# A change to a kernel

A Trainium2 kernel in raw Bass. Each change is traced through the code before it is run; then its result is given, and at the end why.

## The inputs

From the reference program:

~~~python
kernel_name = 'mk_perceiver_d2_seqx_r4_6875f8'
~~~

The reference program's inputs, by name, type and shape:

~~~text
x: float32 [2, 256, 256]
ctx_1024: float32 [2, 4096, 256]
L0_xattn_Wq: float32 [256, 512]
L0_xattn_Wk: float32 [256, 512]
L0_xattn_Wv: float32 [256, 512]
L0_xattn_Wo: float32 [512, 256]
L0_xattn_bo: float32 [256]
L0_attn_wq: float32 [256, 256]
L0_attn_wk: float32 [256, 256]
L0_attn_wv: float32 [256, 256]
L0_attn_wgq: float32 [256, 128]
L0_attn_wgk: float32 [256, 128]
L0_attn_wgv: float32 [256, 128]
L0_attn_r_out_w: float32 [128, 256]
L0_attn_gate_local_w: float32 [16, 16]
L0_attn_gate_remote_w: float32 [16, 16]
L0_attn_w_out: float32 [256, 256]
L0_ffn_gate_w: float32 [256, 8]
L0_ffn_w1: float32 [8, 256, 1024]
L0_ffn_b1: float32 [8, 1024]
L0_ffn_w2: float32 [8, 1024, 256]
L0_ffn_b2: float32 [8, 256]
L1_xattn_wq: float32 [256, 256]
L1_xattn_bq: float32 [256]
L1_xattn_wk: float32 [256, 256]
L1_xattn_bk: float32 [256]
L1_xattn_wv: float32 [256, 256]
L1_xattn_bv: float32 [256]
L1_xattn_wo: float32 [256, 256]
L1_xattn_bo: float32 [256]
L1_attn_w: float32 [256]
L1_attn_u: float32 [256]
L1_attn_mix_k: float32 [256]
L1_attn_mix_v: float32 [256]
L1_attn_mix_r: float32 [256]
L1_attn_Wk: float32 [256, 256]
L1_attn_Wv: float32 [256, 256]
L1_attn_Wr: float32 [256, 256]
L1_attn_Wo: float32 [256, 256]
L1_ffn_Wr: float32 [8, 256]
L1_ffn_W1: float32 [8, 256, 1024]
L1_ffn_W2: float32 [8, 1024, 256]
~~~

## The kernel

This version passes the check below. Parts that the changes do not touch are left out, as marked.

~~~python
import numpy as np
import concourse.bass as bass
from concourse import mybir
from contextlib import ExitStack
F32 = mybir.dt.float32
BF16 = mybir.dt.bfloat16
F32R = mybir.dt.float32r
U32 = mybir.dt.uint32
ALU = mybir.AluOpType
ACT = mybir.ActivationFunctionType
AX = mybir.AxisListType
B, S, D = 2, 256, 256
# ... lines 13 to 15 left out
CHUNK = 512
NCH = CTX // CHUNK
KT = CHUNK // 128
# ... lines 19 to 22 left out
UNITS = 4
CHUNKS = UNITS * NCH
LAG = NCH + 1
STEPS = CHUNKS + LAG
HPU0, HPU1 = 4, 8
TURNED = CHUNKS // 2
VRING = 10
ERING = LAG + 1
# ... lines 31 to 36 left out
def is_turned(g):
    return 0 <= g < CHUNKS and g // NCH % 2 == 0
def turned_up_to(g):
    return sum(is_turned(n) for n in range(g + 1))
def perceiver(nc, ins, out):
    ctx = ExitStack()
    with ctx:
# ... lines 44 to 63 left out
        def at(name, start, shape, dt=F32):
            return nc.alloc_sbuf_tensor_at(name, [128, *shape], dt, offset=base + 4 * start)
        arena = at("arena", 0, [20480])[:]
        q_hi, q_hh, q_lm = (at(f"q_{part}", 20480 + 4096 * n, [16, S], F32R) for n, part in enumerate(("hi", "hh", "lm")))
        c_hi, c_lo = (at(f"c_{part}", 32768 + 1024 * n, [2, CHUNK], F32R) for n, part in enumerate(("hi", "lo")))
        w_split = at("w_split", 34816, [4, 1024], F32R)
        wk_hi, wk_lo, wv_hi, wv_lo = (w_split[:, n, :].rearrange("p (f n) -> p f n", f=2) for n in range(4))
# ... lines 71 to 74 left out
        xn, xnT = P[:, 0, :].rearrange("p (t d) -> p t d", t=TT), P[:, 1, :].rearrange("p (f t) -> p f t", f=2)
        k0 = at("k0", 0, [LAG, HPU0, CHUNK], F32R)
        v0 = at("v0", 18432, [LAG, KT, 256])
        w0 = at("w0", 27648, [HPU0, CHUNK], F32R)
# ... lines 79 to 84 stand in the diff
        raw0 = at("raw0", 15360, [3, 2, 512])
        oT0 = qT
        wout0 = at("wout0", 34816, [4, D])
        c1 = [(at("c_hi1", 38912, [2, CHUNK], F32R), at("c_lo1", 43008, [2, CHUNK], F32R)), (c_hi, c_lo)]
        ef1 = at("ef1", 0, [ERING, 2, CHUNK], F32R)
        v1 = at("v1", 10240, [VRING, KT, 16, 17])
        st1 = at("st1", 21120, [4, CHUNK], F32R)
# ... lines 92 to 104 left out
        split_ctx = nc.dram_tensor("split_ctx", (B, NCH, 2, 128, 2 * CHUNK), F32).ap()
        bank = [ctx.enter_context(nc.psum_tensor(f"bank{i}", [128, 512], F32)) for i in (0, 1)]
        score = [ctx.enter_context(nc.psum_tensor(f"score{i}", [128, 1024], F32)) for i in range(2)]
# ... lines 108 to 115 left out
        set0 = phase("set0", "wk wv wq w0 whl qp q wo op res bias")
# ... lines 117 to 122 left out
            def n(self, key, count):
                return count + self.base[key]
# ... lines 125 to 133 left out
        CROSS = "ctx tr ch cl cw cr0 cr1 kp kh kl vp v ms red m mt mr md qh qs ql s p av st0 st1 st2 st3 acc accd d dc rd o ob"
        total0 = dict(ctx=16 * TURNED, tr=2 * TURNED, ch=2 * TURNED, cl=2 * TURNED, cw=32 * TURNED, cr0=16 * TURNED, cr1=16 * TURNED, kp=2 * CHUNKS, kh=2 * CHUNKS, kl=2 * CHUNKS,
                      vp=2 * CHUNKS, v=2 * CHUNKS, ms=8 * CHUNKS, red=8 * CHUNKS, m=UNITS, mt=UNITS, mr=UNITS, md=16 * UNITS,
                      qh=8 * UNITS, qs=0, ql=4 * UNITS, s=4 * CHUNKS, p=4 * CHUNKS, av=2 * CHUNKS, acc=6 * CHUNKS - 4, accd=2 * CHUNKS + 4,
                      st0=16 * CHUNKS, st1=16 * CHUNKS, st2=16 * CHUNKS, st3=16 * CHUNKS, d=UNITS, dc=UNITS - 1, rd=UNITS + 1, o=UNITS + 1, ob=UNITS)
        cross_sems = phase("x", CROSS)
        a0 = Phase(cross_sems, {k: 0 for k in total0})
        a1 = Phase(cross_sems, total0)
# ... lines 142 to 151 stand in the diff
        def query_bank1(j):
            return score[0][:, 0:S] if j == 0 else mix[:, 0:S]
        def query_bank(j):
            return score[1][:, 512 * j:512 * j + S] if j < 2 else mix[:, 0:S]
        def values1(u, i):
# ... lines 157 to 162 stand in the diff
            if t // NCH % 2 == 0:
                return [(), (0, 1), (), (2, 3, 4, 5), (), (), (), ()], (4, 6), 3
            return [(), (0, 1), (), (2, 3), (4, 5), (), (), ()], (5, 7), 4
        def done0(t, use):
            kind, n = use[0], int(use[1:] or 0)
            if kind == "d":
                return ("dc", (t - LAG) // NCH) if t > LAG and (t - LAG) % NCH == 0 else None
            if kind == "m":
                return ("red", 8 * (t - 1) + n + 1) if LAG <= t <= CHUNKS else None
            if kind == "t":
                return ("cl", 2 * half_index(t + 1) + n + 1) if is_turned(t + 1) else None
            return ({"k": "kl", "v": "v"}[kind], 2 * t + n + 1) if 0 <= t < CHUNKS else None
        def done1(t, use):
            kind, n = use[0], int(use[1:])
            if kind == "m":
                return ("red", 16 * (t - 1) + n + 1) if LAG <= t <= CHUNKS else None
            if not 0 <= t < CHUNKS:
                return None
            if kind == "v":
# ... lines 182 to 190 stand in the diff
            return 0 if t >= LAG else {"k0": 0, "v0": 1, "v1": 2}[use]
        def bank_of(a, t, use):
            return ring[place_of(a, t, use)]
        def freed(a, t, use):
            place, done = place_of(a, t, use), done0 if a is a0 else done1
            earlier = uses_of(a, t)[:uses_of(a, t).index(use)]
# ... lines 197 to 255 left out
        cm = once("cm", dict(a0="sp", a1="sp", b0="sp", b1="sp", h="pe", g="act", y="pe", yc="dve"), "lp t ex c xh xl pa pw pm pmc tr trc s res iota wr")
# ... lines 257 to 288 left out
        rw_y, rw_x = (at(f"rw_{k}", 3072 * n, [3, 2, B, S]) for n, k in enumerate("yx"))
        rw_e, rw_d, rw_Bc, rw_sr, rw_bv, rw_A, rw_A2, rw_B2, rw_num, rw_den, rw_out = (
            at(f"rw_{k}", 6144 + 1024 * n, [2, B, S]) for n, k in enumerate("e d Bc sr bv A A2 B2 num den out".split()))
        rw_o, rw_p, rw_q = (at(f"rw_{k}", 17408 + 1032 * n, [2, B, S + 1]) for n, k in enumerate("o p q".split()))
# ... lines 293 to 309 left out
        before = P[:, 3, 0:128]
        @program.sync
        def _(sp):
# ... lines 313 to 316 left out
            def cross0():
                a = a0
# ... lines 319 to 321 left out
                        sp.wait_ge(a["tr"], a.n("tr", 2 * half_index(g)))
                    sp.dma_start(c_in[:], chunks[half_index(g)]).then_inc(a["ctx"], 16)
                def store_split(g):
# ... lines 325 to 337 stand in the diff
                        sp.wait_ge(a["kl"], a.n("kl", 2 * g + 2))
                    if g:
                        sp.wait_ge(a["s"], a.n("s", 4 * (g - 1) + h + 1))
                    sp.dma_start(w0[0:64, h, :].bitcast(F32), k0[rows, g % LAG, h, :].bitcast(F32)).then_inc(a[f"st{h}"], 16)
                context(0)
                for n, w in ((1, "Wk"), (0, "Wq"), (2, "Wv")):
                    sp.dma_start(raw0[:, n, :, :], ins[f"L0_xattn_{w}"].rearrange("(f p) n -> p f n", p=128)).then_inc(set0[w.lower()], 16)
                sp.dma_start(row[0:1, 0:D], ins["L0_xattn_bo"].rearrange("(a n) -> a n", a=1)).then_inc(set0["bias"], 16)
                context(1)
# ... lines 347 to 352 stand in the diff
                    if is_turned(t + 2):
# ... lines 354 to 360 stand in the diff
                        sp.dma_start(wout0[:], ins["L0_xattn_Wo"].rearrange("(k p) n -> p k n", p=128)).then_inc(set0["wo"], 16)
                        attention_weights()
            def load_split1(g):
                a, (u, i) = a1, divmod(g, NCH)
                if g >= 2:
                    before_u, before_i = divmod(g - 2, NCH)
                    if before_u % 2 == 0:
                        sp.wait_ge(a["vp"], a.n("vp", values1(before_u, before_i) + 2))
                    else:
                        sp.wait_ge(a["kp"], a.n("kp", g - 1))
                for part in range(2):
                    sp.dma_start(c1[g % 2][part][:].rearrange("p f n -> p (f n)").bitcast(F32), split_ctx[u // 2, i, part]).then_inc(a[f"cr{g % 2}"], 16)
            def weights1():
                for n, w in enumerate(("w", "u", "mix_k", "mix_v", "mix_r")):
                    for f in range(2):
                        sp.dma_start(rw_vec[:, n, f:f + 1], ins[f"L1_attn_{w}"][128 * f:128 * f + 128].rearrange("(p a) -> p a", a=1)).then_inc(rw["w"], 16)
                for n, w in enumerate(("wq", "wk", "wv")):
                    sp.dma_start(nat1[:, n, :, :], ins[f"L1_xattn_{w}"].rearrange("(o p) n -> p o n", p=128)).then_inc(set1["w"], 16)
                sp.dma_start(wo_nat[:], ins["L1_xattn_wo"].rearrange("(o p) n -> p o n", p=128)).then_inc(set1["w"], 16)
                sp.wait_ge(a0["cw"], a0.n("cw", 32 * TURNED))
                load_split1(0)
                sp.dma_start(row[0:1, 0:D], ins["L1_xattn_bo"].rearrange("(a n) -> a n", a=1)).then_inc(set1["bias"], 16)
                for n, w in enumerate(("bq", "bk")):
# ... lines 384 to 392 left out
            def cross1():
                stage_free(3)
                for g in range(1, CHUNKS):
                    load_split1(g)
                    if g == LAG:
                        sp.wait_ge(set1["wop"], 2)
                        for n, w in enumerate(("Wk", "Wv", "Wr", "Wo")):
                            sp.dma_start(rw_nat[:, n], ins[f"L1_attn_{w}"].rearrange("(o p) n -> p o n", p=128)).then_inc(rw["w"], 16)
            def attention_weights():
                for n, w in enumerate(("wq", "wk", "wv")):
                    sp.dma_start(la_wqkv[:, n], ins[f"L0_attn_{w}"].rearrange("(f p) n -> p f n", p=128)).then_inc(la["w"], 16)
                for n, w in enumerate(("wgq", "wgk", "wgv")):
# ... lines 405 to 410 left out
                for n, w in enumerate(("gate_local_w", "gate_remote_w")):
# ... lines 412 to 462 left out
        def _(pool):
# ... lines 464 to 517 left out
            def cross1():
# ... lines 519 to 521 left out
                pool.memset(v1[:, :, :, :, 16:17], 1.0).then_inc(set1["ones"], 1)
                pool.wait_ge(set1["ones"], 1)
                def queries(u):
                    if u >= 2:
                        pool.wait_ge(a["s"], a.n("s", 8 * NCH * (u - 1)))
                    for k in range(4):
                        pool.wait_ge(a["qh"], a.n("qh", 8 * u + 2 * k + 2))
                        for block in (0, 2):
                            if u or k or block:
                                pool.wait_ge(a["qs"], a.n("qs", 8 * u + 2 * k + block // 2))
                            pool.tensor_copy(qs1[32 * block:32 * block + 32, u % 2, 2 * k:2 * k + 2, :],
                                             masked_queries1(u)[32 * k:32 * k + 32, 2 * k:2 * k + 2, :].bitcast(F32)).then_inc(a["qs"], 1)
                    pool.wait_ge(a["qs"], a.n("qs", 8 * u + 8))
                def stage_keys(g, k):
# ... lines 536 to 540 left out
                    for block, part in ((0, 0), (1, 0), (2, 1)):
                        pool.tensor_copy(st1[32 * block:32 * block + 32, k, :], ef1[rows, g % ERING, part, :].bitcast(F32)).then_inc(a[f"st{k}"], 16)
# ... lines 543 to 551 left out
                queries(0)
                high_queries(1)
                for g in range(CHUNKS):
                    if g % NCH == 2 and g // NCH + 1 < UNITS:
                        queries(g // NCH + 1)
# ... lines 557 to 614 left out
        def _(act):
# ... lines 616 to 624 left out
            def turned(n):
                ln = LN[n]
                act.wait_ge(ln["tr"], ln.n("tr", 1))
                act.activation(xnT[:, 0, :], bank[0][:], ACT.Copy).then_inc(ln["xT"], 1)
            def layer_norm(n):
                deviation(n)
                turned(n)
            def context_high(g, f):
                a = a0
# ... lines 634 to 640 stand in the diff
                for f in range(2):
                    context_high(0, f)
                act.wait_ge(set0["wk"], 16)
                act.activation(wk_hi, raw0[:, 1, :, :], ACT.Copy).then_inc(set0["w0"], 1)
                turned(0)
                act.wait_ge(set0["wv"], 16)
                act.activation(wv_hi, raw0[:, 2, :, :], ACT.Copy).then_inc(set0["w0"], 1)
            def cross0():
                a = a0
                def weights_of(u):
                    return unit_of(u)[1]
                def scaled_queries(j):
                    b, n = divmod(j, 4)
                    act.wait_ge(set0["qp"], j + 1)
                    act.activation(qT[:, n, S * b:S * b + S], query_bank(j), ACT.Copy, scale=64 ** -0.5).then_inc(set0["q"], 1)
                def queries(u, h):
                    b, half = unit_of(u)
                    rows = slice(64 * (h % 2), 64 * (h % 2) + 64)
                    act.wait_ge(set0["q"], min(2 * u + 2, 8))
                    if u == 3 and h == 0:
                        act.wait_ge(a["s"], a.n("s", 4 * NCH))
                    for dst in (slice(0, 64), slice(64, 128)):
                        act.activation(qh0[dst, u % 3, h, :], qT[rows, 2 * half + h // 2, S * b:S * b + S], ACT.Copy).then_inc(a["qh"], 1)
# ... lines 664 to 672 left out
                def keys(g, n):
                    src = bank_of(a, g, f"k{n}")
                    act.wait_ge(a["kp"], a.n("kp", 2 * g + n + 1))
                    act.activation(k0[0:64, g % LAG, 2 * n, :], src[0:64], ACT.Copy)
                    act.activation(k0[64:128, g % LAG, 2 * n + 1, :], src[64:128], ACT.Copy).then_inc(a["kh"], 1)
                def values(g, n):
                    act.wait_ge(a["vp"], a.n("vp", 2 * g + n + 1))
                    act.activation(v0[:, g % LAG, 2 * n:2 * n + 2, :].rearrange("p k d -> p (k d)"), bank_of(a, g, f"v{n}")[:],
                                   ACT.Copy).then_inc(a["v"], 1)
                def shift_row(u):
                    if u:
                        act.wait_ge(a["md"], a.n("md", 16 * u))
                    act.wait_ge(a["mt"], a.n("mt", u + 1))
                    act.activation(shift[0:8, :], score[1][0:8, 0:128], ACT.Copy).then_inc(a["mr"], 1)
                    act.wait_ge(a["mr"], a.n("mr", u + 1))
                    act.dma_start(ql0[64:65, u % 2, :, :].rearrange("a h q -> a (h q)").bitcast(F32), shift[0:8, :].bitcast(F32)).then_inc(a["md"], 16)
                def mixed(u):
                    b, half = unit_of(u)
                    act.wait_ge(a["av"], a.n("av", 2 * NCH * (u + 1)))
                    act.activation(oT0[:, 2 * half:2 * half + 2, S * b:S * b + S], mix[:].rearrange("p (n q) -> p n q", n=2),
                                   ACT.Copy).then_inc(a["ob"], 1)
                def sums(u):
                    act.wait_ge(a["d"], a.n("d", u + 1))
                    if u:
                        act.wait_ge(a["o"], a.n("o", u))
# ... lines 698 to 709 stand in the diff
                        for h in range(HPU0):
                            weights(g, h)
                    if t < CHUNKS:
                        for n in range(2):
                            keys(t, n)
                    if 1 <= t <= 6:
                        scaled_queries(t + 1)
                    if t % NCH == 0 and 0 < t <= CHUNKS:
# ... lines 718 to 729 stand in the diff
                act.activation(shift[0:1, 0:1], ones[0:1, 0:1], ACT.Sqrt)
                for n in range(3):
                    act.wait_ge(set1["wT"], n + 1)
                    pt = score[n // 2][:, 512 * (n % 2):512 * (n % 2) + 512]
                    if n == 2:
                        act.activation(wqT1[:], pt.rearrange("p (f n) -> p f n", f=2), ACT.Copy).then_inc(set1["wTc"], 1)
                    else:
                        hi = (wk_hi, wv_hi)[n]
                        act.activation(hi[:, :, 0:256], pt.rearrange("p (f n) -> p f n", f=2), ACT.Copy).then_inc(set1["w0"], 1)
            def cross1():
# ... lines 740 to 747 left out
                def keys(g):
                    half = unit_of(g // NCH)[1]
                    act.wait_ge(a["kp"], a.n("kp", g + 1))
                    act.activation(ef1[:, g % ERING, 0, :], bank_of(a, g, "k0")[:], ACT.Identity, bias=bias[:, 2 + half:3 + half]).then_inc(a["kh"], 1)
                def values(u, i, n):
                    count = values1(u, i) + n + 1
                    act.wait_ge(a["vp"], a.n("vp", count))
                    act.activation(v1[:, (NCH * (u // 2) + i) % VRING, 2 * n:2 * n + 2, :, 0:16],
                                   bank_of(a, NCH * u + i, f"v{n}")[:].rearrange("p (k h d) -> p k h d", k=2, h=16), ACT.Copy).then_inc(a["v"], 1)
                def shift_row(u):
                    if u:
                        act.wait_ge(a["md"], a.n("md", 16 * u))
                    act.wait_ge(a["mt"], a.n("mt", u + 1))
                    act.activation(shift[0:16, :], score[1][0:16, 0:128], ACT.Copy).then_inc(a["mr"], 1)
                    act.wait_ge(a["mr"], a.n("mr", u + 1))
                    act.dma_start(qs1[96:97, u % 2, :, :].rearrange("a h q -> a (h q)").bitcast(F32), shift[0:16, :].bitcast(F32)).then_inc(a["md"], 16)
                def mixed(u):
                    b, half = unit_of(u)
                    act.wait_ge(a["av"], a.n("av", 8 * NCH * (u + 1)))
                    act.activation(oT1[:, 2 * half:2 * half + 2, S * b:S * b + S], mix[:].rearrange("p (n q) -> p n q", n=2),
                                   ACT.Copy).then_inc(a["ob"], 1)
                def sums(u):
# ... lines 770 to 772 left out
                    act.activation(den1[:], score[1][:, 0:512].rearrange("p (n q) -> p n q", n=2), ACT.Copy).then_inc(a["dc"], 1)
                for t in range(STEPS):
                    g = t - LAG
                    u, i = divmod(t, NCH)
                    if g < 0:
                        keys(t)
                        if u % 2 == 0:
                            values(u, i, 0)
                            values(u, i, 1)
                        if t in (4, 5):
                            act.wait_ge(set1["wop"], t - 3)
                            act.activation(wout1[:, 2 * (t - 4):2 * (t - 4) + 2, :], mix[:].rearrange("p (k n) -> p k n", k=2), ACT.Copy).then_inc(set1["wTc"], 1)
                        if t == NCH:
                            shift_row(0)
# ... lines 787 to 792 left out
                    for n in range(8):
                        weights(g, n)
                        if t < CHUNKS:
                            if n == slots_of(t)[2] and (i or u % 2 == 0):
                                keys(t)
                            if i and n in (5, 7) and u % 2 == 0:
                                values(u, i, n // 2 - 2)
                    if i == 0:
                        if t <= CHUNKS:
                            shift_row(u - 1)
# ... lines 803 to 806 left out
                        if t < CHUNKS and u % 2 == 0:
                            values(u, i, 0)
                            values(u, i, 1)
            def local_attention():
                act.wait_ge(la["pd"], 1)
                for f in range(2):
                    act.wait_ge(la["pj"], 2 * f + 1)
                    act.activation(la_QT[:, f, :], score[f][:, 0:TOK], ACT.Copy).then_inc(la["pa"], 1)
                    act.wait_ge(la["pj"], 2 * f + 2)
                    act.activation(la_KT[:, f, WIN:], score[f][:, TOK:2 * TOK], ACT.Copy).then_inc(la["pa"], 1)
                    act.wait_ge(la["pa"], 3 * f + 1)
                    act.activation(la_Qm[:, 4 * f, :, 0, :], la_QT[:, f, :].rearrange("p (n q) -> p n q", q=WIN), ACT.Copy, scale=la_maskq[:, 0:1]).then_inc(la["pa"], 1)
                act.wait_ge(la["pj"], 5)
                act.activation(la_GQT[:], bank[2][:], ACT.Copy).then_inc(la["pa"], 1)
                act.wait_ge(la["gp"], 1)
                act.activation(la_gate[:], bank[3][:, 384:512].rearrange("p (n w a) -> p n w a", w=2, a=PAIRS), ACT.Sigmoid).then_inc(la["ga"], 1)
                for n in range(2):
                    act.wait_ge(la["pv"], 3 + n)
                    act.activation(la_V[:, 4 + 2 * n:6 + 2 * n, :, 0:HD], bank[2 + n][:].rearrange("p (w h d) -> p w h d", w=2, d=HD), ACT.Copy).then_inc(la["pa"], 1)
                def exponentials(n):
# ... lines 827 to 830 left out
                    for k in range(PAIRS):
                        part = la_S[:, n % 3, 128 * k:128 * k + 128]
                        last = act.activation(part, part, ACT.Exp, bias=la_m[:, n % 3, k:k + 1])
                    last.then_inc(la["e"], 1)
                def turned_context(n):
# ... lines 836 to 839 left out
                    act.activation(la_cT[:, blk // 2 % 2, :, WIN * (blk % 2):WIN * (blk % 2) + WIN],
                                   bank[1][:, 128 * (blk % 2):128 * (blk % 2) + 128].rearrange("p (r q) -> p r q", r=2), ACT.Copy).then_inc(la["ctc"], 1)
                exponentials(0)
                for n in range(len(LA_UNITS)):
# ... lines 844 to 847 left out
                    for k in range(2):
                        act.wait_ge(la["tr"], 2 * n + k + 1)
                        act.activation(la_PT[:, n % 2, 512 * k:512 * k + 512], bank[2 + k][:], ACT.Copy).then_inc(la["pt"], 1)
# ... lines 851 to 853 left out
            def dense_mixture():
                def high_w1(e):
                    act.wait_ge(em["w"], em.n("w", 16 * e + 16))
                    act.wait_ge(em["h"], em.n("h", FM * e))
                    act.activation(w1_hi, w1raw, ACT.Copy).then_inc(em["w1h"], 1)
                def expert(e, last=False):
                    for m in range(FM):
# ... lines 861 to 863 left out
                        if m == 1:
                            act.wait_ge(em["w2"], em.n("w2", 16 * e + 16))
                            act.wait_ge(em["y"], em.n("y", TT * e))
                            act.activation(w2_hi, w2raw, ACT.Copy).then_inc(em["w2h"], 1)
# ... lines 868 to 878 left out
            def rwkv():
# ... lines 880 to 883 left out
                for n in range(3):
                    for f in range(2):
                        act.activation(rw_y[:, n, f, :, 1:S], xt[:, f, :, 0:S - 1], ACT.Copy, scale=rw_rest[:, n, f:f + 1]).then_inc(rw["y"], 1)
# ... lines 887 to 898 left out
            def chunk_mixture():
                act.wait_ge(LN[5]["xn"], LN[5].n("xn", TT))
                act.activation(xn_hi, xn, ACT.Copy).then_inc(cm["xh"], 1)
                act.wait_ge(cm["t"], cm.n("t", 1))
                act.activation(tw[:, 1, :], tw[:, 0, :], ACT.Exp).then_inc(cm["ex"], 1)
                for n in range(4):
                    act.wait_ge(cm["pm"], cm.n("pm", n + 1))
                    act.activation(permT[:, n // 2, 512 * (n % 2):512 * (n % 2) + 512], score[n // 2][:, 512 * (n % 2):512 * (n % 2) + 512],
                                   ACT.Copy).then_inc(cm["pmc"], 1)
# ... lines 908 to 943 left out
        def _(pe):
# ... lines 945 to 952 left out
            def turn(g, f):
                a = a0
                if f == 0:
                    pe.wait_ge(a["ctx"], a.n("ctx", 16 * half_index(g) + 16))
                dst = place_free(a, g - 1, f"t{f}")
                for k in range(KT):
                    last = nc.tensor.transpose(dst[:, 128 * k:128 * k + 128], c_in[:, k, 128 * f:128 * f + 128], ident[:])
                last.then_inc(a["tr"], 1)
            def place_free(a, t, use):
                before_it = freed(a, t, use)
                if before_it:
                    pe.wait_ge(a[before_it[0]], a.n(*before_it))
                return bank_of(a, t, use)
            def three(dst, pairs):
                for n, (l, r) in enumerate(pairs):
                    last = mm(dst, l, r, start=(n == 0), stop=(n == len(pairs) - 1))
                return last
            def project(dst, cols_of_k, hi, lo, wk):
                (k_hi, k_lo), cols = wk, cols_of_k
                return three(dst, [(w[:, f, cols], v[:, f, :]) for f in range(2) for w, v in ((k_hi, hi), (k_hi, lo), (k_lo, hi))])
            def project_values(dst, k, hi, lo, cols):
                keys = slice(128 * k, 128 * k + 128)
                return three(dst, [(v[:, f, keys], w[:, f, cols]) for f in range(2) for v, w in ((hi, wv_hi), (hi, wv_lo), (lo, wv_hi))])
# ... lines 976 to 981 stand in the diff
                a = a0
                def scores(g, h):
                    u, i = divmod(g, NCH)
# ... lines 985 to 992 left out
                    for k in range(KT):
                        o, keys = score[h % 2][:, S * k:S * k + S], slice(128 * k, 128 * k + 128)
                        mm(o, k0[:, g % LAG, h, keys], qh0[:, u % 3, h, :], start=True, stop=False)
                        last = mm(o, w0[0:65, h, keys], ql0[0:65, u % 2, h, :], start=False, stop=True)
                    last.then_inc(a["s"], 1)
                def maxima(g, h):
# ... lines 999 to 1003 left out
                    early = g + 1 < LAG
                    if early and 4 * g + h >= 2:
                        pe.wait_ge(a["red"], a.n("red", 8 * g + 2 * h - 2))
                    for q in range(2):
                        dst = score[h % 2][:, 512 * q:512 * q + 512] if early else place_free(a, g + 1, f"m{2 * h + q}")[:]
                        mm(dst, qh0[:, u % 3, h, 128 * q:128 * q + 128], k0[:, g % LAG, h, :], start=True, stop=True).then_inc(a["ms"], 1)
                def mixture(g, n):
                    u, i = divmod(g, NCH)
                    if i == 0 and n == 0:
                        if u == 0:
                            pe.wait_ge(set0["q"], 8)
# ... lines 1015 to 1018 left out
                    for k in range(KT):
                        for j in range(2):
                            h = 2 * n + j
                            last = mm(mix[64 * j:64 * j + 64, S * n:S * n + S], v0[:, g % LAG, k, 64 * h:64 * h + 64],
                                      P[:, h, S * k:S * k + S], start=False, stop=False, skip_group_check=True, tile_position=(0, 64 * j))
                    last.then_inc(a["av"], 1)
                def keys(g, n):
                    half = unit_of(g // NCH)[1]
                    if n == 0 and is_turned(g):
                        pe.wait_ge(a["cl"], a.n("cl", 2 * half_index(g) + 2))
                    elif n == 0:
# ... lines 1030 to 1041 stand in the diff
                    if u:
                        pe.wait_ge(a["p"], a.n("p", 4 * NCH * u))
                    nc.tensor.transpose(score[1][0:8, 0:128], mneg[:, 0:8], ident[:]).then_inc(a["mt"], 1)
                def sums(u):
# ... lines 1046 to 1048 left out
                    dst = place_free(a, NCH * (u + 1) + LAG, "d")
                    for h in range(HPU0):
                        n, j = divmod(h, 2)
                        for k in range(2):
                            last = mm(dst[64 * j:64 * j + 64, S * n:S * n + S], ones[:, 0:64], sum0[:, h, S * k:S * k + S],
                                      start=(k == 0), stop=(k == 1), tile_position=(0, 64 * j))
                    last.then_inc(a["d"], 1)
                def queries(j):
                    b, n = divmod(j, 4)
                    if j > 2:
                        pe.wait_ge(set0["q"], j)
                    for f in range(2):
                        last = mm(query_bank(j), raw0[:, 0, f, 128 * n:128 * n + 128], xnT[:, f, S * b:S * b + S], start=(f == 0), stop=(f == 1))
                    last.then_inc(set0["qp"], 1)
                pe.wait_ge(set0["whl"], 1)
                for t in range(STEPS):
                    g = t - LAG
                    if t == 1:
                        pe.wait_ge(set0["q"], 2)
                    if g > 0 and g % NCH == 0:
                        sums(g // NCH - 1)
                    for h in range(HPU0):
                        if g >= 0:
                            scores(g, h)
                        if 1 <= t <= CHUNKS:
                            maxima(t - 1, h)
# ... lines 1075 to 1082 stand in the diff
                            keys(t, 1)
                        if t % NCH == 0 and t <= CHUNKS:
                            shift_row(t // NCH - 1)
                        mixture(g, 0)
                        mixture(g, 1)
                    if t == 0:
                        pe.wait_ge(set0["wq"], 16)
                        pe.wait_ge(LN[0]["xT"], LN[0].n("xT", 2))
                        queries(0)
# ... lines 1092 to 1103 stand in the diff
                pe.wait_ge(set0["bias"], 16)
                output(set0, a, oT0, wout0, sums)
            def output(setup, a, oT, wout, sums):
                def bias_row(n):
# ... lines 1108 to 1141 left out
            def cross1():
                a = a1
                def queries(j):
                    b, n = divmod(j, 2)
                    if j >= 2:
                        pe.wait_ge(set1["q"], j)
                    for f in range(2):
                        last = mm(query_bank1(j), wqT1[:, f, 128 * n:128 * n + 128], xnT[:, f, S * b:S * b + S], start=(f == 0), stop=(f == 1))
                    last.then_inc(set1["qp"], 1)
                def output_weights(j):
# ... lines 1152 to 1156 left out
                    for k in (2 * j, 2 * j + 1):
                        for o in range(2):
                            last = nc.tensor.transpose(mix[:, 256 * (k % 2) + 128 * o:256 * (k % 2) + 128 * o + 128],
# ... lines 1160 to 1178 left out
                def maxima(g, h):
# ... lines 1180 to 1184 left out
                    early = g + 1 < LAG
                    if early and 8 * g + h >= 2:
                        pe.wait_ge(a["red"], a.n("red", 16 * g + 2 * h - 2))
                    for q in range(2):
                        dst = score[h % 2][:, 512 * q:512 * q + 512] if early else place_free(a, g + 1, f"m{2 * h + q}")[:]
                        mm(dst, masked_queries1(u)[:, h, 128 * q:128 * q + 128], ef1[:, g % ERING, 0, :], start=True, stop=True).then_inc(a["ms"], 1)
# ... lines 1191 to 1208 left out
                def keys(g, products=range(6)):
                    half, (hi, lo) = unit_of(g // NCH)[1], c1[g % 2]
                    cols = slice(128 * half, 128 * half + 128)
                    for k in products:
                        f, (w, c) = k // 3, ((wk_hi, hi), (wk_hi, lo), (wk_lo, hi))[k % 3]
                        if k == 0:
                            pe.wait_ge(a[f"cr{g % 2}"], a.n(f"cr{g % 2}", 32 * (g // 2) + 32))
                            place_free(a, g, "k0")
                        last = mm(bank_of(a, g, "k0")[:], w[:, f, cols], c[:, f, :], start=(k == 0), stop=(k == 5))
                        if k == 5:
                            last.then_inc(a["kp"], 1)
                def values(g, n):
                    dst = place_free(a, g, f"v{n}")
                    for k in (2 * n, 2 * n + 1):
                        last = project_values(dst[:, 256 * (k % 2):256 * (k % 2) + 256], k, *c1[g % 2], slice(0, 256))
                    last.then_inc(a["vp"], 1)
                def shift_row(u):
                    pe.wait_ge(a["m"], a.n("m", u + 1))
                    if u:
                        pe.wait_ge(a["p"], a.n("p", 8 * NCH * u))
                    nc.tensor.transpose(score[1][0:16, 0:128], mneg[:, 0:16], ident[:]).then_inc(a["mt"], 1)
# ... lines 1230 to 1306 left out
            def local_attention():
                pe.wait_ge(la["w"], 432)
                pe.wait_ge(LN[1]["xT"], LN[1].n("xT", 2))
                def project(dst, pairs):
                    for k, (l, r) in enumerate(pairs):
                        last = mm(dst, l, r, start=(k == 0), stop=(k == len(pairs) - 1))
                    return last
                def values(n):
                    if n == 2:
                        pe.wait_ge(la["ga"], 1)
                    for k in range(2):
                        w = 2 * n + k
                        if w:
                            last = project(bank[n][:, 256 * k:256 * k + 256],
                                           [(xnT[:, f, WIN * (w - 1):WIN * (w + 1)], la_wqkv[:, 2, f, :]) for f in range(2)])
                        else:
                            for r in range(2):
                                for f in range(2):
                                    mm(bank[0][64 * r:64 * r + 64, 0:256], xnT[:, f, 0:WIN], la_wqkv[:, 2, f, :], start=(f == 0), stop=(f == 1), tile_position=(0, 64 * r))
                    last.then_inc(la["pv"], 1)
# ... lines 1327 to 1335 left out
                def scores(n):
                    kind, k = LA_UNITS[n]
                    dst = score[n % 2]
# ... lines 1339 to 1349 left out
                def turn(n):
                    pe.wait_ge(la["e"], n + 1)
                    for k in range(2):
                        if n:
                            pe.wait_ge(la["pt"], 2 * n - 1 + k)
                        else:
                            pe.wait_ge(la["pa"], 8 + k)
                        for j in range(4):
                            last = nc.tensor.transpose(bank[2 + k][:, 128 * j:128 * j + 128],
                                                       la_S[:, n % 3, 512 * k + 128 * j:512 * k + 128 * j + 128], ident[:])
                        last.then_inc(la["tr"], 1)
# ... lines 1361 to 1408 left out
                for f in range(2):
                    for w in range(2):
                        project(score[f][:, TOK * w:TOK * w + TOK], [(la_wqkv[:, w, k, 128 * f:128 * f + 128], xnT[:, k, :]) for k in range(2)]).then_inc(la["pj"], 1)
                project(bank[2][:], [(la_wg[:, 0, f, :], xnT[:, f, :]) for f in range(2)]).then_inc(la["pj"], 1)
# ... lines 1413 to 1578 left out
            turn(0, 0)
            turn(0, 1)
# ... lines 1581 to 1601 left out
        def _(dve):
# ... lines 1603 to 1625 left out
                dve.wait_ge(ln["tr"], ln.n("tr", 1))
                v.tensor_copy(xnT[:, 1, :], bank[1][:]).then_inc(ln["xT"], 1)
                dve.wait_ge(ln["xT"], ln.n("xT", 2))
            def layer_norm(n):
# ... lines 1630 to 1636 stand in the diff
                dve.wait_ge(a["ms"], a.n("ms", per_chunk * g + 2 * h + 2))
                v.tensor_reduce(mx[:, 0, g, 2 * h:2 * h + 2], score[h % 2][:].rearrange("p (q k) -> p q k", q=2), AX.X, ALU.max).then_inc(a["red"], 2)
            def low_weights(setup, n, lo, src, hi):
                dve.wait_ge(setup["w0"], n + 1)
                v.tensor_tensor(lo, src, hi.bitcast(F32), ALU.subtract).then_inc(setup["whl"], 1)
# ... lines 1642 to 1657 left out
            def cross0():
                a = a0
                def reduce(g, h):
                    u, i = divmod(g, NCH)
                    for q in range(2):
                        n = 2 * h + q
                        dve.wait_ge(a["ms"], a.n("ms", 8 * g + n + 1))
                        v.tensor_reduce(mx0[:, u % 2, i, n:n + 1], bank_of(a, g + 1, f"m{n}")[:], AX.X, ALU.max).then_inc(a["red"], 1)
# ... lines 1666 to 1670 left out
                def low_keys(g, n):
                    src = bank_of(a, g, f"k{n}")
                    dve.wait_ge(a["kh"], a.n("kh", 2 * g + n + 1))
                    v.tensor_tensor(k0[64:128, g % LAG, 2 * n, :], src[0:64], k0[0:64, g % LAG, 2 * n, :].bitcast(F32), ALU.subtract)
                    v.tensor_tensor(k0[0:64, g % LAG, 2 * n + 1, :], src[64:128], k0[64:128, g % LAG, 2 * n + 1, :].bitcast(F32),
                                    ALU.subtract).then_inc(a["kl"], 1)
                def low_queries(u, h):
                    b, half = unit_of(u)
                    rows = slice(64 * (h % 2), 64 * (h % 2) + 64)
# ... lines 1680 to 1702 left out
                        dve.wait_ge(a["accd"], a.n("accd", 2 * g + 1))
                        v.tensor_tensor(sum0[:, 3, :], sum0[:, 3, :], high, ALU.add).then_inc(a["accd"], 1)
                def context_of(g):
# ... lines 1706 to 1713 stand in the diff
                    for h in range(HPU0):
                        if LAG <= t <= CHUNKS:
# ... lines 1716 to 1726 stand in the diff
                        divide(a, g // NCH - 1, oT0, den0[:]).then_inc(a["o"], 1)
                    if g == CHUNKS - 1:
                        for h in (1, 2, 3):
                            last_sums(h)
                    elif g >= 0:
                        sums(g)
                    if is_turned(t + 1):
# ... lines 1734 to 1739 left out
                residual(set0)
# ... lines 1741 to 1744 left out
            def weights1():
                for n, (lo, hi) in enumerate(((wk_lo, wk_hi), (wv_lo, wv_hi))):
                    low_weights(set1, n, lo[:, :, 0:256], score[0][:, 512 * n:512 * n + 512].rearrange("p (f n) -> p f n", f=2), hi[:, :, 0:256])
            def cross1():
                a = a1
                def scaled_queries(j):
                    b, n = divmod(j, 2)
                    dve.wait_ge(set1["qp"], j + 1)
                    v.tensor_scalar(qT1[:, n, S * b:S * b + S], query_bank1(j), bias[:, n:n + 1], 16 ** -0.5, ALU.add, ALU.mult).then_inc(set1["q"], 1)
# ... lines 1754 to 1758 left out
                def low_queries(u, h):
                    b, half = unit_of(u)
                    rows = slice(32 * (h // 2), 32 * (h // 2) + 32)
# ... lines 1762 to 1766 left out
                def reduce(g, h):
                    u, i = divmod(g, NCH)
                    for q in range(2):
                        n = 2 * h + q
                        dve.wait_ge(a["ms"], a.n("ms", 16 * g + n + 1))
                        v.tensor_reduce(mx1[:, u % 2, i, n:n + 1], bank_of(a, g + 1, f"m{n}")[:], AX.X, ALU.max).then_inc(a["red"], 1)
# ... lines 1773 to 1777 left out
                def low_keys(g):
                    half = unit_of(g // NCH)[1]
                    dve.wait_ge(a["kh"], a.n("kh", g + 1))
                    v.scalar_tensor_tensor(out=ef1[:, g % ERING, 1, :], in0=bank_of(a, g, "k0")[:], scalar=bias[:, 2 + half:3 + half],
# ... lines 1782 to 1789 left out
                def finish_part(u, part, h):
                    b, half = unit_of(u)
                    den = den1[:].rearrange("p n q -> p (n q)")
                    if part == 1:
# ... lines 1794 to 1799 left out
                    if part == 2 and h % 4 == 1:
# ... lines 1801 to 1805 left out
                    if part == 3 and h % 4 == 1:
# ... lines 1807 to 1811 left out
                scaled_queries(0)
                high_queries(0)
                for t in range(STEPS):
                    g = t - LAG
                    u, i = divmod(t, NCH)
                    for h in range(HPU1):
                        if LAG <= t <= CHUNKS:
                            reduce(t - 1, h)
                        if 1 <= t < LAG:
                            reduce_early(a, mx1, 16, t - 1, h)
                        if (t < LAG and h == 1) or ((i or u % 2 == 0) and LAG <= t < CHUNKS and h == slots_of(t)[2] + 1):
# ... lines 1823 to 2014 left out
            def rwkv():
# ... lines 2016 to 2034 left out
                def states(m):
                    values = by_batch(rw_product(1, m))
# ... lines 2037 to 2047 left out
                    v.tensor_tensor(rw_bv[:, m], rw_Bc[:, m], values, ALU.mult).then_inc(rw["ad"], 1)
# ... lines 2049 to 2149 left out
~~~

## The check

Each version is built for the chip and then run in the instruction-level simulator with its race detector on. The run must end, and the outputs must be finite and agree with the reference within bounds. A version can fail by a data race, a semaphore race, a deadlock, NaN or inf, wrong values, a read of memory that it has not written, or a refusal by the build. The simulator fills memory that was never written with NaN and refuses most reads of bytes that still belong to an earlier tile. The race detector takes semaphore waits and drains, with what follows from them, as order. Queue order serves between TensorE's matmuls and transposes, except in the row-tile case below; on another engine it does not order a compute instruction's write after an earlier compute instruction's read, whatever the distance. It also counts as data races, when nothing orders them, two engines on one PSUM bank and 32-partition quadrant, reads included; two matmuls from different row tiles of one tiling mode into one bank and quadrant; and two Pool instructions in which different Q7 cores both read or both write the same 16 partitions, the cores being counted from each operand's start partition. A wait on an engine's compute instruction covers its earlier compute instructions. Most reads of SBUF or PSUM bytes last written under another tensor's name are refused, padding included.

## Change 1, to the kernel above

~~~diff
--- before.py
+++ after.py
@@ -79,6 +79,7 @@
         sum0 = at("sum0", 29696, [HPU0, 512])
         qh0 = at("qh0", 31744, [3, HPU0, S], F32R)
         c_hi0, c_lo0 = c0 = [at(f"c_{part}0", 41984 + 1024 * n, [2, CHUNK], F32R) for n, part in enumerate(("hi", "lo"))]
+        c_first = [at(f"c_first_{part}", 46080 + 1024 * n, [2, CHUNK], F32R) for n, part in enumerate(("hi", "lo"))]
         ql0 = at("ql0", 48128, [2, HPU0, S], F32R)
         den0 = at("den0", 50176, [2, S])
         mx0 = at("mx0", 50688, [2, NCH, 8])
@@ -142,10 +143,12 @@
         ln_counts = dict(var=1, std=1, xn=TT, tr=1, xT=2)
         ln_sems = {k: sem(f"ln_{k}") for k in ln_counts}
         LN = [Phase(ln_sems, {k: n * total for k, total in ln_counts.items()}) for n in range(6)]
-        ring = (bank[0], bank[2], bank[3])
         mix = bank[1]
+        ring = (bank[0], bank[2], bank[3], mix)
         order0 = ["d", *(f"m{n}" for n in range(8)), "k0", "k1", "v0", "v1", "t0", "t1"]
+        opening0 = ["k0", "k1", "t0", "t1", "v0", "v1"]
         place0 = {use: n % 3 for n, use in enumerate(order0)}
+        in_ring = {use: n for n, use in enumerate(("k0", "k1", "t0", "t1", "v1"))}
         order1 = [*(f"m{n}" for n in range(16)), "k0", "v0", "v1"]
         def output_bank(n):
             return bank[2 + n][:, 0:D] if n < 2 else score[0][:, 512 * (n - 2):512 * (n - 2) + D]
@@ -157,6 +160,8 @@
             return 2 * (NCH * (u // 2) + i)
         def masked_queries1(u):
             return qm1[:] if u % 2 == 0 else qm1b[:, :, 256:512]
+        def split0(g):
+            return c_first if g <= NCH and g % 2 == 0 else c0
         def slots_of(t):
             if t >= CHUNKS or t % (2 * NCH) == NCH:
                 return [()] * 8, (4, 6), 3
@@ -182,9 +187,13 @@
                 return ("v", values1(t // NCH, t % NCH) + n + 1) if t // NCH % 2 == 0 else None
             return ("kl", t + 1)
         def uses_of(a, t):
-            return order0 if a is a0 else order1
+            if a is a0:
+                return opening0 if 0 <= t < NCH else order0
+            return order1
         def place_of(a, t, use):
             if a is a0:
+                if 0 <= t < NCH:
+                    return 3 if use == "v0" else (5 * t + in_ring[use] + 1) % 3
                 return place0[use]
             if use[0] == "m":
                 return 1 + int(use[1:]) % 2
@@ -325,13 +334,13 @@
                     u, i = divmod(g, NCH)
                     sp.wait_ge(a["cl"], a.n("cl", 2 * half_index(g) + 2))
                     for part in range(2):
-                        sp.dma_start(split_ctx[u // 2, i, part], c0[part][:].rearrange("p f n -> p (f n)").bitcast(F32)).then_inc(a["cw"], 16)
+                        sp.dma_start(split_ctx[u // 2, i, part], split0(g)[part][:].rearrange("p f n -> p (f n)").bitcast(F32)).then_inc(a["cw"], 16)
                 def load_split(g):
                     u, i = divmod(g, NCH)
-                    sp.wait_ge(a["vp"], a.n("vp", 2 * g))
+                    sp.wait_ge(a["vp"], a.n("vp", 2 * (g if g > NCH + 1 else g - 1)))
                     sp.wait_ge(a["cw"], a.n("cw", 32 * turned_up_to(g)))
                     for part in range(2):
-                        sp.dma_start(c0[part][:].rearrange("p f n -> p (f n)").bitcast(F32), split_ctx[u // 2, i, part]).then_inc(a[f"cr{g % 2}"], 16)
+                        sp.dma_start(split0(g)[part][:].rearrange("p f n -> p (f n)").bitcast(F32), split_ctx[u // 2, i, part]).then_inc(a[f"cr{g % 2}"], 16)
                 def stage_keys(g, h):
                     rows = slice(64 * (h % 2), 64 * (h % 2) + 64)
                     if h == 0:
@@ -347,6 +356,8 @@
                 store_split(0)
                 for t in range(STEPS):
                     g = t - LAG + 1
+                    if t == NCH:
+                        load_split(t + 1)
                     if 0 <= g < CHUNKS:
                         for h in range(HPU0):
                             stage_keys(g, h)
@@ -354,7 +365,7 @@
                         context(t + 2)
                     if is_turned(t + 1):
                         store_split(t + 1)
-                    if t + 1 < CHUNKS and not is_turned(t + 1):
+                    if t + 1 < CHUNKS and not is_turned(t + 1) and t != NCH:
                         load_split(t + 1)
                     if t == CHUNKS:
                         sp.wait_ge(a["vp"], a.n("vp", 2 * CHUNKS))
@@ -634,7 +645,7 @@
                 act.wait_ge(a["tr"], a.n("tr", 2 * half_index(g) + f + 1))
                 if f == 0 and is_turned(g - 1):
                     act.wait_ge(a["cw"], a.n("cw", 32 * turned_up_to(g - 1)))
-                act.activation(c_hi0[:, f, :], bank_of(a, g - 1, f"t{f}")[:], ACT.Copy).then_inc(a["ch"], 1)
+                act.activation(split0(g)[0][:, f, :], bank_of(a, g - 1, f"t{f}")[:], ACT.Copy).then_inc(a["ch"], 1)
             def weights0():
                 act.activation(bias[:, 0:TT], ones[:, 0:TT], ACT.Sqrt)
                 deviation(0)
@@ -698,12 +709,6 @@
                     act.activation(den0[:], bank[0][:].rearrange("p (n q) -> p n q", n=2), ACT.Copy).then_inc(a["dc"], 1)
                 for t in range(STEPS):
                     g = t - LAG
-                    if t == 1:
-                        scaled_queries(0)
-                        scaled_queries(1)
-                        act.wait_ge(set0["q"], 2)
-                        for h in range(HPU0):
-                            queries(0, h)
                     if g > 0 and g % NCH == 0:
                         sums(g // NCH - 1)
                     if g >= 0:
@@ -718,12 +723,27 @@
                         shift_row(t // NCH - 1)
                     if g >= 0 and g % NCH == NCH - 1:
                         mixed(g // NCH)
-                    if t < CHUNKS:
+                    if t == 0:
+                        scaled_queries(0)
+                        scaled_queries(1)
+                        queries(0, 0)
+                    if t < NCH:
+                        if is_turned(t + 1):
+                            for f in range(2):
+                                context_high(t + 1, f)
+                        values(t, 0)
+                        if t == 0:
+                            queries(0, 1)
+                        values(t, 1)
+                        if t == 0:
+                            queries(0, 2)
+                            queries(0, 3)
+                    elif t < CHUNKS:
                         for n in range(2):
                             values(t, n)
-                    if is_turned(t + 1):
-                        for f in range(2):
-                            context_high(t + 1, f)
+                        if is_turned(t + 1):
+                            for f in range(2):
+                                context_high(t + 1, f)
                     if t % NCH in (2, 3, 4, 5) and t // NCH + 1 < UNITS:
                         queries(t // NCH + 1, t % NCH - 2)
             def weights1():
@@ -976,6 +996,8 @@
             def clear_mix(a, u):
                 if u:
                     pe.wait_ge(a["ob"], a.n("ob", u))
+                elif a is a0:
+                    pe.wait_ge(a["v"], a.n("v", 2 * NCH))
                 for n in range(4):
                     mm(mix[:, 128 * n:128 * n + 128], zeros[:], zeros[:], start=(n == 0), stop=False, skip_group_check=True)
             def cross0():
@@ -1030,12 +1052,12 @@
                         pe.wait_ge(a[f"cr{g % 2}"], a.n(f"cr{g % 2}", 32 * (half_index(g) // 2) + 32))
                     dst = place_free(a, g, f"k{n}")
                     tile = 128 * (2 * half + n)
-                    project(dst[:], slice(tile, tile + 128), *c0, (wk_hi, wk_lo)).then_inc(a["kp"], 1)
+                    project(dst[:], slice(tile, tile + 128), *split0(g), (wk_hi, wk_lo)).then_inc(a["kp"], 1)
                 def values(g, n):
                     half = unit_of(g // NCH)[1]
                     dst = place_free(a, g, f"v{n}")
                     for k in (2 * n, 2 * n + 1):
-                        last = project_values(dst[:, 256 * (k % 2):256 * (k % 2) + 256], k, *c0, slice(256 * half, 256 * half + 256))
+                        last = project_values(dst[:, 256 * (k % 2):256 * (k % 2) + 256], k, *split0(g), slice(256 * half, 256 * half + 256))
                     last.then_inc(a["vp"], 1)
                 def shift_row(u):
                     pe.wait_ge(a["m"], a.n("m", u + 1))
@@ -1075,8 +1097,6 @@
                         if g < 0 and h:
                             if h < 3:
                                 keys(t, h - 1)
-                            if h == 3 and t == NCH:
-                                shift_row(0)
                     if g >= 0:
                         if t < CHUNKS:
                             keys(t, 0)
@@ -1092,12 +1112,19 @@
                         queries(1)
                     if 1 <= t <= 6:
                         queries(t + 1)
+                    if t < NCH and is_turned(t + 1):
+                        turn(t + 1, 0)
+                        turn(t + 1, 1)
                     if t < CHUNKS:
                         if t == 0:
                             pe.wait_ge(set0["whl"], 2)
+                        if 1 <= t <= 6:
+                            pe.wait_ge(set0["q"], t + 2)
                         values(t, 0)
+                        if t == NCH:
+                            shift_row(0)
                         values(t, 1)
-                    if is_turned(t + 1):
+                    if t >= NCH and is_turned(t + 1):
                         turn(t + 1, 0)
                         turn(t + 1, 1)
                 pe.wait_ge(set0["wo"], 16)
@@ -1630,7 +1657,7 @@
                 normalise(n)
                 turned(n)
             def context_low(g, f):
-                a, (hi, lo) = a0, c0
+                a, (hi, lo) = a0, split0(g)
                 dve.wait_ge(a["ch"], a.n("ch", 2 * half_index(g) + f + 1))
                 v.tensor_tensor(lo[:, f, :], bank_of(a, g - 1, f"t{f}")[:], hi[:, f, :].bitcast(F32), ALU.subtract).then_inc(a["cl"], 1)
             def reduce_early(a, mx, per_chunk, g, h):
@@ -1706,8 +1733,8 @@
                     for f in range(2):
                         context_low(g, f)
                 context_of(0)
+                low_weights(set0, 0, wk_lo, raw0[:, 1, :, :], wk_hi)
                 turned(0)
-                low_weights(set0, 0, wk_lo, raw0[:, 1, :, :], wk_hi)
                 low_weights(set0, 1, wv_lo, raw0[:, 2, :, :], wv_hi)
                 for t in range(STEPS):
                     g = t - LAG
@@ -1716,11 +1743,11 @@
                             reduce(t - 1, h)
                         if 1 <= t < LAG:
                             reduce_early(a, mx0, 8, t - 1, h)
-                        if t < LAG and h in (1, 2):
+                        if t < NCH and h in (1, 2):
                             low_keys(t, h - 1)
                     if t % NCH == 0 and 0 < t <= CHUNKS:
                         maximum(t // NCH - 1)
-                    if LAG <= t < CHUNKS:
+                    if NCH <= t < CHUNKS:
                         low_keys(t, 0)
                         low_keys(t, 1)
                     if g > 0 and g % NCH == 0:
~~~

### Trace

1. Hunks in order.
   - `c_first`: two [2,512] tensors at words 46080 and 47104, ending at 48128.
   - `ring` gains `mix` (bank[1]) as place 3. `opening0` and `in_ring` are new.
   - `split0(g)` picks `c_first` for even g up to NCH, else `c0`.
   - `uses_of` and `place_of`: a new layout for t below NCH.
   - SP: `store_split` and `load_split` use `split0`, the `vp` count is lowered for early g, and `load_split(NCH+1)` comes earlier.
   - ACT: `context_high` target, `scaled_queries(0/1)` and `queries(0,h)` moved to t = 0, and `context_high(t+1)` before `values` in the opening.
   - PE: `clear_mix` waits on `v`, keys and values take `split0`, `shift_row(0)` moves, `turn` moves before `values`, and a `q` wait precedes `values(t,0)`.
   - DVE: `context_low` target, `low_weights` order, and the `low_keys` split at NCH.

2. Constants. `k0` is [LAG,4,512] from word 0 and `v0` starts at 18432, so LAG = 9, NCH = 8, CHUNKS = 32, STEPS = 41. The size of `v0`, 9·4·256 = 9216, ends at 27648, where `w0` starts. That agrees.

3. Does `c_first` overlap another live tensor? Printed neighbours are `c_lo0`, ending at 44032, and `ql0`, starting at 48128. Lines 80 to 84 show nothing between them. The allocations of lines 71 to 74 are left out, so the printed lines show no clash.

4. Do the rotating places come out in order? At t = -1 `order0` gives t0 place 1 and t1 place 2.
   - t = 0: k0 1, k1 2, t0 0, t1 1, v1 2.
   - t = 1: k0 0, k1 1, t0 2, t1 0, v1 1.
   - t = 2: k0 2, k1 0, t0 1, t1 2, v1 0.
   - t = 7: k0 0, k1 1, t0 2, t1 0, v1 1.
   
   From t = 0 to t = 7 the cycle is unbroken, and the PE issue order (keys, turn, values) matches `opening0`. The LN transposes in bank[0] and bank[1] are left by `pe.wait_ge(LN[0]["xT"], ...2)` at t = 0, before `turn(1,0)` reaches bank[0] and `values(0,0)` reaches mix.

5. Who writes and reads the two split pairs? g = 0, 2, 4, 6 are turned into `c_first` by ACT and DVE, g = 8 is loaded there, and odd g use `c0`. `load_split(8)` waits `vp` 14, so `values(6)` has finished with `c_first`; `cw` 256 covers the stores. `load_split(9)` waits `vp` 16, past `values(7)` in `c0`. `load_split(10)` waits `vp` 20, past `values(9)`. For turned chunks, `context_high(2,0)` waits `tr` 5, and the transpose stands on PE after `keys(1)` and `queries(2)`, hence after `values(0,1)`, the last reader of `c_first`. These close.

6. Can the new waits block for ever? At t = 0 ACT needs `qp` 2, which PE gives before `turn(1)`; `context_high(1)` needs `tr` 4, given before `values(0,0)`. At t = 1 the wait `q >= 3` needs `scaled_queries(2)`, placed on ACT before `context_high(2)`. `clear_mix` waits `v` 16, reached by ACT after t = 7, while the first mixture is at t = 9. No cycle shows.

7. Bank[1] is now used twice in the opening: `values(t,0)` writes all 512 columns, and `query_bank(j)` for j of 2 and more is `mix[:, 0:S]`. Direction one: does `values(t,0)` overwrite a query result still being read? The added `pe.wait_ge(set0["q"], t + 2)` covers `scaled_queries(t+1)` for t = 1 to 6. This closes.

8. Direction two: does `queries(t+1)` write mix while ACT still reads `values(t-1,0)` from it? `queries` does not call `place_free`; its only wait is `if j > 2: pe.wait_ge(set0["q"], j)`. At t = 1, j = 2 has no wait. ACT order at t = 0 is `queries(0,0)`, `context_high(1)`, `values(0,0)`, `queries(0,1)`, `values(0,1)`, `queries(0,2)`, `queries(0,3)`. PE's `maxima(0,h)` reads `qh0` for h up to 3, so a `qh` wait in the left-out lines 999 to 1003 would cover `values(0,0)`. The first trip plausibly closes.

9. t = 2, `queries(3)`. It waits `q >= 3`, that is `scaled_queries(2)`. ACT order at t = 1 is `keys(1,0)`, `keys(1,1)`, `scaled_queries(2)`, `context_high(2,0)`, `context_high(2,1)`, `values(1,0)`. So q = 3 precedes the read of mix by `values(1,0)`, whose increment brings `v` to 3. A wait on a compute instruction covers its engine's earlier compute instructions, not later ones.

10. Does another PE wait before `queries(3)` reach past it?
    - End of t = 1: `turn(2,0)` in place 2 waits for v1 of chunk 0, `v` 2. `turn(2,1)` in place 0 waits `kl` 3. `values(1,0)` waits only for v0 of chunk 0, and `values(1,1)` in place 1 waits for `kl` or `cl` counts.
    - t = 2: `keys(2,0)` in place 2 follows t0 of t = 1, `cl` 5, plus the operand wait `cl` 6. `keys(2,1)` in place 0 follows t1, `cl` 6. DVE's `context_low(2,1)` hangs on `ch` 6, which ACT gives before `values(1,0)`.
    - `maxima(1,h)`: `red` at most 8 + 6 - 2 = 12, given by `reduce_early(1,1)`. On DVE that stands before `low_keys(2,0)`, the first instruction there to need ACT's keys of t = 2. The operand `k0` of chunk 1 needs `kl` 4, behind ACT's `keys(1,1)`, also earlier. `qh` for u = 0 is complete at t = 0.
    
    None reaches `v` 3. `turn(3,0)` would follow place 1's v1 with `v` 4, but it is issued after `queries(3)`.

11. The same gap recurs at t = 3 to 6: `queries(t+1)` waits `q >= t+1`, which ACT gives before `values(t-1,0)`. The access pair is a PE write of mix[:, 0:256] against an ACT read of the whole bank, all quadrants. The Trainium skill's PSUM page says such a pair on one bank and quadrant at once is a collision that the hardware does not arbitrate. Before the change, the opening chunks' value tiles never stood in mix, so the `q` chain sufficed.

12. Remaining places. `shift_row(0)` at t = 8 now sits between `values(8,0)` and `values(8,1)`, and ACT's `shift_row` stands before `values`; no cycle. DVE's `low_keys(8)` after `maximum(0)` is consistent with that order.

13. Weighing: buffers, places and counts hold; the missing order between ACT's `values(1,0)` read and PE's `queries(3)` write in bank[1] holds on every schedule as an unordered pair. Hidden lines could supply it, for example through a `v` wait in `maxima`. The expected first failure is a data race on bank[1] at t = 2.

Verdict before the run: it fails with a data race (chance of passing: 17 in 100).

### Result

The version failed with a data race.

~~~text
PsumBankConflict: PSUM bank conflict (core 0): PE WRITE(bank1) and the earlier Activation READ(bank1) both use PSUM bank 1, partitions 0-31, and nothing orders them: the earlier instruction is Activation instruction #33 and engine PE is only synchronized with Activation instructions through #32.
Prior Instruction I-2426 : ACT Activation wait:S[x_vp]>=3 out=[dt.float32@v0_61_set+1024:[[9216, 128], [1, 512]]] in=[dt.float32@bank1_set:[[512, 128], [1, 512]], 0, 1, 0] func=ActivationFunctionType.Copy  update:S[x_v]++1
Current Instruction I-4975 :  PE Matmult wait:S[set0_q]>=3 out=[dt.float32@bank1_set:[[512, 128], [1, 256]]] in=[dt.float32@P_59_set+1024:[[4096, 128], [1, 256]], dt.float32@raw0_72_set+384:[[3072, 128], [1, 128]]] start_tensor_calc=True stop_tensor_calc=False tile_size=(128, 128) tile_position=(0, 0) 
~~~

## Trying a fix

Steps 8 to 11 found it: PE's `queries(3)` waits only `set0_q>=3` before writing `bank1` while ACT's `values(1,0)`, `x_vp>=3`, reads it. Activation #33 is that read; PE knows only through #32. Each `queries(t + 1)` needs `v` at `2 * t - 1`, in one printed loop.

~~~diff
--- before.py
+++ after.py
@@ -1112,4 +1112,5 @@
                         queries(1)
                     if 1 <= t <= 6:
+                        pe.wait_ge(a["v"], a.n("v", 2 * t - 1))
                         queries(t + 1)
                     if t < NCH and is_turned(t + 1):
~~~

ACT raises `v` to `2 * t - 1` when `values(t-1,0)` has read mix, so all six query writes become ordered after that read; the existing `q` wait orders the next value write. ACT reaches the read from PE work issued in the previous trip, so no cycle appears. The remaining risk is a fault that the race hid: the space of `c_first` against left-out allocations, or the handover at t = 8 and 9. The printed counts there hold. Chance of passing: 82 in 100.

The patched version passed the check.

The pass confirms that the added `v` waits leave no reported race and no deadlock, and that nothing behind them fails in the simulator; the patched version was not run on a chip. The patch cures the fault. The wait at t = 1 may repeat an order that left-out lines give; no run tested it alone. The same wait could stand inside `queries` for j of 2 and more.

## Why change 1 failed

The rule comes from the check: two engines on one PSUM bank and quadrant need an order, reads included. A wait on a compute instruction covers its engine's earlier compute instructions, so a count raised before a read says nothing of that read. Before the change the value tiles stood in the three-bank ring, and ACT's reads of mix in these trips were the scaled queries, which `q` counts. The PSUM page of the Trainium skill says the hardware does not arbitrate such a pair and that colliding reads return wrong data. On a chip ACT's copy can therefore take wrong values when the two meet; this was not run.

The trace in hindsight. The forecast was right. Step 9 decided it, with step 10 ruling out the other PE waits. Step 8 rested on left-out lines in `maxima` for t = 1; the message names the t = 2 pair first, which fits, and the repair's wait of 1 covers that trip too. Step 13 left open a `v` wait in hidden lines, and the result settles that for t = 2. Step 11's recurrences at t = 3 to 6 follow from the printed order, but no run showed them separately. The pass of the patched version supports steps 3, 5, 6 and 12 in the simulator.

To carry over. When a PSUM bank joins a rotating ring, check both directions against every user that writes it outside the ring's wait helper: here the semaphore it waited on was raised before the new reader on the same engine.
